# A change to a kernel

A Trainium2 kernel in raw Bass. Each change is traced through the code before it is run; then its result is given, and at the end why.

## The inputs

From the reference program:

~~~python
kernel_name = 'mk_flamingo_gated_d1_seqx_r8_35eb1a'
~~~

The reference program's inputs, by name, type and shape:

~~~text
x: float32 [32, 128, 128]
ctx_1024: float32 [32, 128, 128]
g_xattn: float32 [1]
g_ffn: float32 [1]
L0_ffn_in_proj_w: float32 [384, 128]
L0_ffn_in_proj_b: float32 [384]
L0_ffn_out_proj_w: float32 [128, 128]
L0_ffn_out_proj_b: float32 [128]
L0_ffn_gate_w: float32 [8, 128]
L0_ffn_gate_b: float32 [8]
L0_ffn_expert_w: float32 [8, 128, 128]
L0_ffn_expert_b: float32 [8, 128]
L0_ffn_ln1_w: float32 [128]
L0_ffn_ln1_b: float32 [128]
L0_ffn_ln2_w: float32 [128]
L0_ffn_ln2_b: float32 [128]
~~~

## The kernel

This version passes the check below. Parts that the changes do not touch are left out, as marked.

~~~python
from contextlib import ExitStack
import numpy as np
import concourse.bass as bass
from concourse import mybir
ALU = mybir.AluOpType
ACT = mybir.ActivationFunctionType
AX_X = mybir.AxisListType.X
F32 = mybir.dt.float32
BF16 = mybir.dt.bfloat16
P = 128
B = 32
H = 16
D = P // H
HS = H // 2
NE = 8
HALF = NE // 2
G = 2
W = G * P
GROUPS = B // G
TILES = G * 4
HEADS = 4
RING = 4
PARTS = 3
SLOTS = 7
Q_PART = (0, 1, 0, 1, 0, 1, 2)
K_PART = (0, 1, 2, 0, 1, 2, 0)
STACK = SLOTS + 1
LAG = 13
AV_LAG = LAG + 2
U_COPY = AV_LAG + 4
U_TURN = U_COPY + 1
U_NORM = U_COPY + 2
U_ADD = U_COPY + 3
UNITS = 2 * GROUPS
SEQS = UNITS * G
LAST_TILE = UNITS * TILES
FIRST_SLOT = -3 * TILES
END_SLOT = LAST_TILE + AV_LAG + 8
AHEAD = 4
LATER = 25
LATE_STEP = 12
SCALE = float(D) ** -0.5
EPS = 1e-5
MASKED = -1e30
def gated_block_kernel(nc, x, ctx_in, g_x, g_f, wq_t, wk_t, wv_t, wo_t, bq, bk, bv, bo,
# ... lines 46 to 48 left out
    with es:
        def sb(name, shape, dt=F32):
            return es.enter_context(nc.sbuf_tensor(name, shape, dt))
        def sem(name):
            return es.enter_context(nc.semaphore(name))
# ... lines 54 to 56 left out
        mkq = sb("mkq", [P, P], BF16)
        wq = sb("wq", [P, P]); wk = sb("wk", [P, P]); wv = sb("wv", [P, P]); wo = sb("wo", [P, P])
        wqp = sb("wqp", [P, P]); wkp = sb("wkp", [P, P])
        bqs = sb("bqs", [P, 1]); bks = sb("bks", [P, 1]); bqsc = sb("bqsc", [P, 1])
        bvb = sb("bvb", [P, P]); bob = sb("bob", [P, P])
        gwt = sb("gwt", [P, NE]); gbb = sb("gbb", [P, NE])
        ewt = sb("ewt", [P, NE * P]); ebs = sb("ebs", [G * NE, W])
        l1w = sb("l1w", [P, P]); l1b = sb("l1b", [P, P]); l2w = sb("l2w", [P, P]); l2b = sb("l2b", [P, P])
        l1wc = sb("l1wc", [P, 1]); l1bc = sb("l1bc", [P, 1])
        cost = sb("cost", [P, P]); sint = sb("sint", [P, P])
        gates = sb("gates_in", [P, 2]); tg = sb("tg", [P, 2])
        mhalf = sb("mhalf", [P, G])
        x_all = sb("x_all", [P, B, P]); c_all = sb("c_all", [P, B, P])
        xn2_all = sb("xn2_all", [P, B, P]); att_all = c_all
        qk = [sb(f"qk{i}", [P, HS, 2, W], BF16) for i in range(RING)]
        krow = sb("krow", [P, W], BF16)
        qrow = [sb(f"qrow{i}", [P, W], BF16) for i in range(2)]
        vaug = [sb(f"vaug{i}", [P, G, H, 48]) for i in range(RING)]
        stats = [sb(f"stats{i}", [P, G, 6]) for i in range(2)]; mv = [sb(f"mv{i}", [P, G, 2]) for i in range(2)]
        ve = [sb(f"ve{i}", [P, G]) for i in range(2)]; rstd = [sb(f"rstd{i}", [P, G]) for i in range(2)]
        xp = [sb(f"xp{i}", [P, G, P]) for i in range(2)]; cp = [sb(f"cp{i}", [P, G, P]) for i in range(2)]
        rc = sb("rc", [P, G, P]); rs = sb("rs", [P, G, P]); xr = sb("xr", [P, G, P])
        txr = sb("txr", [P, 2 * W])
        r32 = sb("r32", [P, 2 * W])
        part = [sb(f"part{i}", [P, 2 * PARTS, W], BF16) for i in range(2)]
        nm = [sb(f"nm{i}", [P, H]) for i in range(2)]
        mr = [sb(f"mr{i}", [P, H]) for i in range(2)]
        mst = [[sb(f"mst{y}{i}", [P, P], BF16) for i in range(2)] for y in range(2)]
        mts = [sb(f"mts{i}", [P, P], BF16) for i in range(2)]
        pt = [sb(f"pt{i}", [P, HEADS, P]) for i in range(4)]
        us = [sb(f"us{i}", [P, W]) for i in range(2)]
        rec = [sb(f"rec{i}", [P, H]) for i in range(2)]; ao = [sb(f"ao{i}", [P, P]) for i in range(2)]
        def ps(name, shape, dt=F32):
            return es.enter_context(nc.psum_tensor(name, shape, dt))
        s_bank = [ps(f"s_bank{i}", [P, 512]) for i in range(2)]
        st_bank = [ps(f"st_bank{i}", [P, 512]) for i in range(2)]
        u_bank = [ps(f"u_bank{i}", [P, 512]) for i in range(2)]
        t_bank = ps("t_bank", [P, 512])
        m_bank = ps("m_bank", [P, 512])
        m_bank_b = m_bank[:, :].bitcast(BF16)
        c_idf = sem("identity_loaded"); c_idb = sem("small_identity_loaded"); c_gates = sem("gates_loaded")
        c_tanh = sem("tanh_ready"); c_half = sem("exponent_set"); c_two = sem("expert_bias_zeroed")
        c_mst = sem("max_stacks_set"); c_low = [sem(f"lower_set{i}") for i in range(RING)]; c_val = [sem(f"value_columns_set{i}") for i in range(RING)]
        c_late = sem("later_constants_loaded"); c_l2 = sem("last_norm_gated"); c_w = sem("weights_permuted")
        c_zero = sem("rows_zeroed"); c_mz = sem("max_stacks_zeroed"); c_rows = sem("constant_rows_set"); c_krow = sem("constant_rows_stacked")
        x_in = [sem(f"x_loaded{i}") for i in range(AHEAD)]
        stat = sem("stats"); rstd_s = sem("rstd_steps"); ln = sem("ln_applied"); ln2 = sem("ln_second_applied"); perm = sem("context_permuted")
        rope = sem("rope_steps"); vx = sem("x_values"); vy = sem("y_values")
        tr = sem("transposed"); txr_s = sem("y_inputs_t_copied"); proj = sem("y_qk_projected")
        vproj = sem("y_v_projected"); h0_s = sem("high_parts"); r_s = sem("rests_of_high")
        h1_s = sem("middle_parts"); h2_s = sem("low_parts")
        stk = [sem(f"stacks_written{i}") for i in range(RING)]; sc = sem("scores"); mx = sem("maxima")
        ms = sem("max_split_steps"); mt = sem("max_transposed"); mts_s = sem("max_t_copied")
        mrow = [sem(f"max_rows_written{b}") for b in range(2)]
        st = sem("scores_t"); ex = sem("exponentials"); av_s = sem("av")
        ucopy = sem("u_copied"); ut = sem("u_transposed"); rec_s = sem("reciprocal"); norm = sem("normalised")
        res = sem("x_residual_added"); biased = sem("attention_bias_added")
        def in_x(u):
            return 0 <= u < GROUPS
        def in_y(u):
            return GROUPS <= u < UNITS
        def is_seq(q):
            return 0 <= q < SEQS
        def seq_at(n, delay):
            q, r = divmod(n - delay, 4)
            return q if r == 0 and is_seq(q) else None
        def pair(t, u):
            g = u % GROUPS
            return t[:, g * G:(g + 1) * G, :]
        def one(t, q):
            return t[:, q % B, :]
        def stacked(u):
            return 16 * STACK * (u // RING + 1)
        def high_parts(u):
            return u + 1 if u < GROUPS else 2 * (u + 1) - GROUPS
        def rows_done(u):
            return (u + 1) * G if u < GROUPS else GROUPS * G + u - GROUPS + 1
        def row(sp, dst, src, semaphore):
            n = src.shape[0]
            sp.dma_start(dst, src.rearrange("(o n) -> o n", o=1).broadcast_to([dst.shape[0], n])
                         ).then_inc(semaphore, 16)
        def value_columns(engine, i):
            engine.memset(vaug[i][:, :, :, :], 0.0).then_inc(c_low[i], 1)
            engine.wait_ge(c_low[i], 1)
            engine.memset(vaug[i][:, :, :, 16 + D:17 + D], 1.0).then_inc(c_val[i], 1)
        def load_one(queue, u, dst, src):
            queue.dma_start(pair(dst, u), pair(src.rearrange("b s d -> s b d"), u)).then_inc(x_in[u % AHEAD], 16)
        def load_inputs(sp, u):
            if u >= AHEAD:
                sp.wait_ge(x_in[u % AHEAD], 32 * (u // AHEAD))
            load_one(sp, u, x_all, x)
            load_one(sp, u, c_all, ctx_in)
        def later_constants(sp, first, end):
            whole = ((mqk, mask_qk), (mkq, mask_kq), (wq, wq_t), (wk, wk_t),
                     (wv, wv_t), (wo, wo_t), (gwt, gate_t), (ewt, exp_t),
                     (ebs[0:NE, 0:P], exp_b), (cost, cos_t), (sint, sin_t))
            rows = ((bvb, bv), (bob, bo), (gbb, gate_b), (l1w, ln1w), (l1b, ln1b), (l2w, ln2w), (l2b, ln2b))
            columns = ((l1wc, ln1w), (l1bc, ln1b))
            for i in range(first, end):
                if i < 11:
                    dst, src = whole[i]
                    sp.dma_start(dst[:, :], src).then_inc(c_late, 16)
                elif i < 18:
                    dst, src = rows[i - 11]
                    row(sp, dst[:, :], src, c_late)
                elif i < 20:
                    dst, src = columns[i - 18]
                    sp.dma_start(dst[:, :], src.rearrange("(n o) -> n o", o=1)).then_inc(c_late, 16)
                elif i == LATER - 1:
                    sp.dma_start(ebs[NE:G * NE, P:W], exp_b).then_inc(c_late, 16)
                elif i < LATER - 1:
# ... lines 168 to 172 left out
        def stack_parts(queue, u, last_part):
            i = u % RING
            for slot in range(SLOTS):
                rq, rk = Q_PART[slot], K_PART[slot]
                if max(rq, rk) == last_part:
                    queue.dma_start(qk[i][slot:P:8, :, :, :],
                                    part[u % 2][:, rq:PARTS + rk + 1:PARTS + rk - rq, :]).then_inc(stk[i], 16)
        def sp_attention(sp):
            for s in range(FIRST_SLOT // TILES, UNITS):
                u = s + 2
                if 0 <= u < UNITS:
                    if u >= RING:
                        sp.wait_ge(st, (u - RING + 1) * TILES)
                    sp.dma_start(qk[u % RING][SLOTS:P:8, :, 0, :], qrow[in_y(u)][:, :]).then_inc(stk[u % RING], 16)
                    sp.wait_ge(h0_s, high_parts(u))
                    stack_parts(sp, u, 0)
                    if u >= 1:
# ... lines 190 to 199 left out
        def pool_attention(pool):
            def deviation(u):
                pool.wait_ge(stat, (u + 1) * 4)
                if u >= 2:
                    pool.wait_ge(ln, rows_done(u - 2))
                by = 1.0 / SCALE ** 2 if in_x(u) else 1.0
                pool.tensor_scalar(ve[u % 2][:, :], mv[u % 2][:, :, 1], by, EPS * by,
                                   ALU.mult, ALU.add).then_inc(rstd_s, 1)
                pool.wait_ge(rstd_s, u * 2 + 1)
                pool.tensor_tensor(rstd[u % 2][:, :], ve[u % 2][:, :], mhalf[:, :], ALU.pow).then_inc(rstd_s, 1)
            def second_row(u):
                pool.wait_ge(rstd_s, u * 2 + 2)
                pool.tensor_scalar(one(xn2_all, u * G + 1), one(x_all, u * G + 1), mv[u % 2][:, 1, 0:1],
                                   rstd[u % 2][:, 1:2], ALU.subtract, ALU.mult).then_inc(ln2, 1)
            def permute_context(u):
                pool.wait_ge(x_in[u % AHEAD], 32 * (u // AHEAD + 1))
                if u >= 2:
                    pool.wait_ge(tr, u - 1)
                pool.tensor_copy(cp[u % 2][:, :, :].rearrange("k b (x hs) -> k b x hs", hs=HS),
                                 pair(c_all, u).rearrange("k b (hs x) -> k b x hs", hs=HS)).then_inc(perm, 1)
            def rotate(u, step):
                k = (u - GROUPS) * 4
                pairs = pair(xn2_all, u).rearrange("q b (i e) -> q b i e", e=2)
                rot = rs[:, :, :].rearrange("q b (i e) -> q b i e", e=2)
                sg = sint[:, :].rearrange("q (i e) -> q i e", e=2)
                if step == 0:
                    pool.wait_ge(ln, rows_done(u))
                    pool.wait_ge(ln2, u - GROUPS + 1)
                    pool.wait_ge(rope, k)
                    pool.tensor_tensor(rc[:, :, :], pair(xn2_all, u), cost[:, :].unsqueeze(1).broadcast_to([P, G, P]),
                                       ALU.mult).then_inc(rope, 1)
                elif step <= 2:
                    e = step - 1
                    pool.tensor_tensor(rot[:, :, :, e], pairs[:, :, :, 1 - e],
                                       sg[:, :, e].unsqueeze(1).broadcast_to([P, G, P // 2]),
                                       ALU.mult).then_inc(rope, 1)
                else:
                    pool.wait_ge(rope, k + 3)
                    pool.wait_ge(tr, u)
                    pool.tensor_tensor(xr[:, :, :], rc[:, :, :], rs[:, :, :], ALU.add).then_inc(rope, 1)
            def add_attention_bias(u):
                pool.wait_ge(tr, u + 1)
                pool.tensor_tensor(pair(xn2_all, u), pair(xn2_all, u), bob[:, :].unsqueeze(1).broadcast_to([P, G, P]),
                                   ALU.add).then_inc(biased, 1)
            def middle_part(u):
                pool.wait_ge(r_s, high_parts(u))
                pool.tensor_scalar(part[u % 2][:, 1:2 * PARTS:PARTS, :], r32[:, :].rearrange("c (o t) -> c o t", o=2), 1.0, 0.0,
                                   ALU.mult, ALU.add).then_inc(h1_s, 1)
            def low_part(u):
                pool.wait_ge(h1_s, u + 1)
                pool.tensor_tensor(part[u % 2][:, 2:2 * PARTS:PARTS, :], r32[:, :].rearrange("c (o t) -> c o t", o=2),
                                   part[u % 2][:, 1:2 * PARTS:PARTS, :], ALU.subtract).then_inc(h2_s, 1)
            def max_split(q):
                b = q % 2
                to = mst[q >= B][b][:, :].rearrange("q (half p hs) -> q half p hs", half=2, hs=HS)
                whole = nm[b][:, :].rearrange("q (half hs) -> q half hs", half=2)
                rest = mr[b][:, :].rearrange("q (half hs) -> q half hs", half=2)
                pool.wait_ge(mx, 4 * q + 4)
                if q >= 2:
# ... lines 259 to 266 left out
            def add_residual(q):
                pool.wait_ge(norm, q + 1)
                pool.tensor_tensor(one(x_all, q), one(x_all, q), ao[q % 2][:, :], ALU.add).then_inc(res, 1)
            for n in range(FIRST_SLOT, END_SLOT):
                s, t = divmod(n, TILES)
                if s == LATE_STEP + 1 and t == 0:
                    pool.wait_ge(c_late, 16 * LATER)
                q = seq_at(n, 4)
                if q is not None:
                    max_split(q)
                q = seq_at(n, U_ADD)
                if q is not None and q < B:
                    add_residual(q)
                if in_y(s + 3):
                    if t == 1:
                        second_row(s + 3)
                        rotate(s + 3, 0)
                    if t == 2:
                        rotate(s + 3, 1)
                        rotate(s + 3, 2)
                if 0 <= s + 2 < UNITS:
                    if t == (4 if in_x(s + 2) else 5):
                        middle_part(s + 2)
                    if t == (5 if in_x(s + 2) else 6):
                        low_part(s + 2)
                if in_y(s + 2) and t == 3:
                    add_attention_bias(s + 2)
                if in_y(s + 3) and t == 5:
                    rotate(s + 3, 3)
                if in_y(s + 4) and t == 7:
                    deviation(s + 4)
                if in_x(s + 3):
                    if t == 5:
                        deviation(s + 3)
                    if t == 6:
                        permute_context(s + 3)
        def pe_attention(pe):
            def transpose_inputs(u):
                if in_x(u):
                    pe.wait_ge(ln, (u + 1) * G)
                    pe.wait_ge(perm, u + 1)
                    srcs = [xp[u % 2][:, 0, :], xp[u % 2][:, 1, :], cp[u % 2][:, 0, :], cp[u % 2][:, 1, :]]
                else:
                    pe.wait_ge(rope, (u - GROUPS + 1) * 4)
                    srcs = [xr[:, 0, :], xr[:, 1, :], one(xn2_all, u * G), one(xn2_all, u * G + 1)]
                if u > GROUPS:
                    pe.wait_ge(vy, u - GROUPS)
                elif u >= 1:
                    pe.wait_ge(r_s, high_parts(u - 1))
                for i, a in enumerate(srcs):
                    ins = pe.transpose(t_bank[:, i * P:(i + 1) * P], a, idf[:, :])
                ins.then_inc(tr, 1)
            def project(u):
                pe.wait_ge(txr_s, u - GROUPS + 1)
                pe.matmul(t_bank[:, 0:W], wqp[:, :], txr[:, 0:W], start=True, stop=True)
                pe.matmul(t_bank[:, W:2 * W], wkp[:, :], txr[:, 0:W], start=True, stop=True).then_inc(proj, 1)
            def project_v(u):
                pe.wait_ge(r_s, high_parts(u))
                for b in range(G):
                    ins = pe.matmul(t_bank[:, b * P:(b + 1) * P], txr[:, (G + b) * P:(G + b + 1) * P], wv[:, :],
                                    start=True, stop=True)
                ins.then_inc(vproj, 1)
            def triangle(bank, mask, block, half):
                rows = slice(64 * half, 64 * half + 64)
                outs = slice(64 * block, 64 * block + 64)
                to = bank[outs, :].rearrange("p (j k) -> p j k", j=HEADS)[:, :, outs]
                pe.matmul(to, idb[rows, rows], mask[rows, rows].unsqueeze(1).broadcast_to([64, HEADS, 64]),
                          start=True, stop=False, skip_group_check=True)
            def product(bank, n, j, keys_first, quarters):
                u, t = divmod(n, TILES)
                b, r, half = t // 4, (t % 4) // 2, t % 2
                rows = slice(64 * half, 64 * half + 64)
                q = qk[u % RING][rows, HEADS * r + j, 0, b * P:(b + 1) * P]
                k = qk[u % RING][rows, HEADS * r + j, 1, b * P:(b + 1) * P]
                fixed, moving = (k, q) if keys_first else (q, k)
                to = bank[:, j * P:(j + 1) * P]
                masked = in_y(u)
                for outs in (slice(0, 64), slice(64, P)) if quarters else (slice(0, P),):
                    ins = pe.matmul(to[outs, :], fixed[:, outs], moving,
                                    start=not masked, stop=True, skip_group_check=masked)
                return ins
            def scores(n, m):
                if n is not None:
                    u, t = divmod(n, TILES)
                    if t == 0:
                        pe.wait_ge(stk[u % RING], stacked(u))
                    if n >= 2:
                        pe.wait_ge(mx, n - 1)
                if m is not None:
                    q, t = divmod(m, 4)
                    if t == 0:
                        pe.wait_ge(mrow[q % 2], 16 * (q // 2 + 1))
                    if m >= 2:
                        pe.wait_ge(ex, m - 1)
                mask_n = n is not None and in_y(n // TILES)
                mask_m = m is not None and in_y(m // TILES)
                quarters = n is None or mask_n
                for i in range(2):
                    if mask_n:
# ... lines 366 to 368 left out
                for j in range(HEADS):
                    if n is not None:
                        ins = product(s_bank[n % 2], n, j, False, quarters)
                        if j == HEADS - 1:
                            ins.then_inc(sc, 1)
                    if m is not None:
                        ins = product(st_bank[m % 2], m, j, True, quarters)
                        if j == HEADS - 1:
                            ins.then_inc(st, 1)
            def av(m):
                u, t = divmod(m, TILES)
                b, r, half = t // 4, (t % 4) // 2, t % 2
                pe.wait_ge(ex, m + 1)
                if t == 0:
                    if in_y(u):
                        pe.wait_ge(vy, u - GROUPS + 1)
                    else:
                        pe.wait_ge(vx, u + 1)
                if t % 4 == 0 and m >= TILES:
                    pe.wait_ge(norm, m // 4 - 1)
                for j in range(HEADS):
                    h = 2 * (HEADS * r + j) + half
                    v = vaug[u % RING][:, b, h, 16 * (1 - half):16 * (1 - half) + 32]
                    ins = pe.matmul(u_bank[b][32 * j:32 * j + 32, r * P:(r + 1) * P], v, pt[m % 4][:, j, :],
                                    start=half == 0, stop=half == 1, skip_group_check=True)
                ins.then_inc(av_s, 1)
            def transpose_max(q):
                pe.wait_ge(ms, 4 * q + 4)
                if q >= 1:
                    pe.wait_ge(mts_s, q)
                pe.transpose(m_bank_b[:, 0:P], mst[q >= B][q % 2][:, :], idb[:, :]).then_inc(mt, 1)
            def transpose_u(q):
                pe.wait_ge(ucopy, q + 1)
                for r in range(2):
                    ins = pe.transpose(u_bank[q % 2][:, W + r * P:W + (r + 1) * P], us[q % 2][:, r * P:(r + 1) * P],
                                       idf[:, :])
                ins.then_inc(ut, 1)
            for n in range(FIRST_SLOT, END_SLOT):
                s, t = divmod(n, TILES)
                if n == 0:
                    pe.wait_ge(c_krow, 16 * RING)
                    pe.wait_ge(c_idb, 16)
                if s == LATE_STEP + 2 and t == 0:
                    pe.wait_ge(c_late, 16 * LATER)
                    pe.wait_ge(c_w, 3)
                q = seq_at(n, 6)
                if q is not None:
                    transpose_max(q)
                tile_n = n if 0 <= n < LAST_TILE else None
                tile_m = n - LAG if 0 <= n - LAG < LAST_TILE else None
                if tile_n is not None or tile_m is not None:
                    scores(tile_n, tile_m)
                if 0 <= n - AV_LAG < LAST_TILE:
                    av(n - AV_LAG)
                q = seq_at(n, U_TURN)
                if q is not None:
                    transpose_u(q)
                if in_x(s + 2) and t == 1:
                    transpose_inputs(s + 2)
                if in_y(s + 2):
                    if t == 0:
                        transpose_inputs(s + 2)
                    if t == 2:
                        project(s + 2)
                    if t == 5:
                        project_v(s + 2)
        def act_attention(act):
            def high_part(u):
                if in_x(u):
                    act.wait_ge(tr, u + 1)
                else:
                    act.wait_ge(proj, u - GROUPS + 1)
                if u >= 2:
                    act.wait_ge(stk[(u - 2) % RING], stacked(u - 2))
                if in_x(u):
                    act.activation(part[u % 2][:, 0:2 * PARTS:PARTS, :],
                                   t_bank[:, :].rearrange("c (o t) -> c o t", o=2), ACT.Copy).then_inc(h0_s, 1)
                else:
                    for o, bias in enumerate((bqsc, bks)):
                        act.activation(part[u % 2][:, PARTS * o, :], t_bank[:, o * W:(o + 1) * W], ACT.Identity,
                                       bias=bias[:, :]).then_inc(h0_s, 1)
            def copy_inputs_t(u):
                act.wait_ge(tr, u + 1)
                if u > GROUPS:
                    act.wait_ge(vproj, u - GROUPS)
                act.activation(txr[:, :], t_bank[:, :], ACT.Copy).then_inc(txr_s, 1)
            def values(u):
                act.wait_ge(x_in[u % AHEAD], 32 * (u // AHEAD + 1))
                if u >= RING:
                    act.wait_ge(av_s, (u - RING + 1) * TILES)
                else:
                    act.wait_ge(c_val[u], 1)
                act.activation(vaug[u % RING][:, :, :, 16:16 + D],
                               pair(c_all, u).rearrange("k b (h d) -> k b h d", d=D), ACT.Copy).then_inc(vx, 1)
            def exp(m):
                act.wait_ge(st, m + 1)
                if m >= 4:
                    act.wait_ge(av_s, m - 3)
                act.activation(pt[m % 4][:, :, :].rearrange("k j q -> k (j q)"), st_bank[m % 2][:, :],
                               ACT.Exp).then_inc(ex, 1)
            def copy_max(q):
                act.wait_ge(mt, q + 1)
                if q >= 2:
                    act.wait_ge(mrow[q % 2], 16 * (q // 2))
                act.activation(mts[q % 2][:, :], m_bank_b[:, 0:P], ACT.Copy).then_inc(mts_s, 1)
                act.wait_ge(mts_s, q + 1)
                act.dma_start(qk[(q // G) % RING][SLOTS:P:8, :, 0, (q % G) * P:(q % G + 1) * P],
                              mts[q % 2][:, :]).then_inc(mrow[q % 2], 16)
            def copy_u(q):
                act.wait_ge(av_s, 4 * q + 4)
                if q >= 2:
                    act.wait_ge(ut, q - 1)
                act.activation(us[q % 2][:, :], u_bank[q % 2][:, 0:W], ACT.Copy).then_inc(ucopy, 1)
            for n in range(FIRST_SLOT, END_SLOT):
                s, t = divmod(n, TILES)
                if s == LATE_STEP and t == TILES - 1:
                    act.wait_ge(c_late, 16 * LATER)
                    for dst, src, by in ((wqp, wq, SCALE), (wkp, wk, 1.0)):
                        act.activation(dst[:, :].rearrange("i (half d hs) -> i half d hs", half=2, hs=HS),
                                       src[:, :].rearrange("i (d hs half) -> i half d hs", half=2, hs=HS),
                                       ACT.Copy, scale=by).then_inc(c_w, 1)
                    act.activation(bqsc[:, :], bqs[:, :], ACT.Copy, scale=SCALE).then_inc(c_w, 1)
                    act.wait_ge(c_w, 3)
                q = seq_at(n, 6)
                if q is not None:
                    copy_max(q)
                if 0 <= n - LAG < LAST_TILE:
                    exp(n - LAG)
                q = seq_at(n, U_COPY)
                if q is not None:
                    copy_u(q)
                if in_x(s) and t == 4:
                    values(s)
                if in_x(s + 2) and t == 2:
                    high_part(s + 2)
                if s + 2 == 0 and t == 4:
                    act.wait_ge(h1_s, 1)
                    stack_parts(act, 0, 1)
                if in_y(s + 2):
                    if t == 1:
                        copy_inputs_t(s + 2)
                    if t == 3:
                        high_part(s + 2)
        def dve_attention(dve):
            def statistics(u):
                if in_x(u):
                    dve.wait_ge(x_in[u % AHEAD], 32 * (u // AHEAD + 1))
                else:
                    dve.wait_ge(res, (u - GROUPS + 1) * G)
                if u >= 2:
                    dve.wait_ge(ln, rows_done(u - 2))
                if in_y(u - 2):
                    dve.wait_ge(ln2, u - 2 - GROUPS + 1)
                for b in range(G):
                    dve.bn_stats(stats[u % 2][:, b, :], one(x_all, u * G + b)).then_inc(stat, 1)
                dve.wait_ge(stat, u * 4 + 2)
                for b in range(G):
                    dve.bn_aggr(mv[u % 2][:, b, :], stats[u % 2][:, b, :]).then_inc(stat, 1)
            def normalised(u):
                dve.wait_ge(rstd_s, u * 2 + 2)
                if u >= 2:
                    dve.wait_ge(tr, u - 1)
                for b in range(G):
                    dve.tensor_scalar(xp[u % 2][:, b, :].rearrange("q (x hs) -> q x hs", hs=HS),
                                      one(x_all, u * G + b).rearrange("q (hs x) -> q x hs", hs=HS),
                                      mv[u % 2][:, b, 0:1], rstd[u % 2][:, b:b + 1],
                                      ALU.subtract, ALU.mult).then_inc(ln, 1)
            def first_row(u):
                dve.wait_ge(rstd_s, u * 2 + 2)
                dve.tensor_scalar(one(xn2_all, u * G), one(x_all, u * G), mv[u % 2][:, 0, 0:1],
                                  rstd[u % 2][:, 0:1], ALU.subtract, ALU.mult).then_inc(ln, 1)
            def rest_of_high(u):
                dve.wait_ge(h0_s, high_parts(u))
                if u >= 1:
                    dve.wait_ge(h2_s, u)
                if in_x(u):
                    dve.tensor_tensor(r32[:, :].rearrange("c (o t) -> c o t", o=2),
                                      t_bank[:, :].rearrange("c (o t) -> c o t", o=2),
                                      part[u % 2][:, 0:2 * PARTS:PARTS, :], ALU.subtract).then_inc(r_s, 1)
                else:
                    for o, bias in enumerate((bqsc, bks)):
                        dve.scalar_tensor_tensor(out=r32[:, o * W:(o + 1) * W], in0=t_bank[:, o * W:(o + 1) * W],
                                                 scalar=bias[:, 0:1], in1=part[u % 2][:, PARTS * o, :],
                                                 op0=ALU.add, op1=ALU.subtract).then_inc(r_s, 1)
            def values(u):
                dve.wait_ge(vproj, u - GROUPS + 1)
                dve.wait_ge(av_s, (u - RING + 1) * TILES)
                dve.tensor_tensor(vaug[u % RING][:, :, :, 16:16 + D],
                                  t_bank[:, 0:W].rearrange("k (b h d) -> k b h d", b=G, d=D),
                                  bvb[:, :].rearrange("k (h d) -> k h d", d=D).unsqueeze(1)
                                  .broadcast_to([P, G, H, D]), ALU.add).then_inc(vy, 1)
            def maxima(n):
                q, t = divmod(n, 4)
                r, half = t // 2, t % 2
                dve.wait_ge(sc, n + 1)
                if t == 0 and q >= 2:
                    dve.wait_ge(ms, 4 * (q - 2) + 4)
                first = HS * half + HEADS * r
                dve.tensor_reduce(nm[q % 2][:, first:first + HEADS],
                                  s_bank[n % 2][:, :].rearrange("q (j k) -> q j k", j=HEADS),
                                  AX_X, ALU.max, negate=True).then_inc(mx, 1)
            def normalise(q):
# ... lines 571 to 576 left out
                if q >= B:
                    dve.tensor_tensor(one(att_all, q).rearrange("q (h d) -> q h d", d=D),
                                      view[:, :, 0:D], rb, ALU.mult).then_inc(norm, 1)
                else:
                    if q >= 2:
                        dve.wait_ge(res, q - 1)
# ... lines 583 to 585 left out
            for n in range(FIRST_SLOT, END_SLOT):
                s, t = divmod(n, TILES)
                if n == TILES:
                    dve.wait_ge(c_tanh, 1)
                if s == LATE_STEP + 2 and t == 0:
                    dve.wait_ge(c_late, 16 * LATER)
                    dve.wait_ge(c_w, 3)
                if 0 <= n < LAST_TILE:
                    maxima(n)
                q = seq_at(n, U_NORM)
                if q is not None:
                    normalise(q)
                if in_x(s + 2):
                    if t == 0:
                        normalised(s + 2)
                    if t == 3:
                        rest_of_high(s + 2)
                if in_x(s + 3) and t == 4:
                    statistics(s + 3)
                if n == FIRST_SLOT + 5:
                    value_columns(dve, 0)
                if n == FIRST_SLOT + TILES + 2:
                    value_columns(dve, 1)
                if n == FIRST_SLOT + 2 * TILES + 2:
                    value_columns(dve, 2)
                if in_y(s + 4) and t == 5:
                    statistics(s + 4)
                if in_y(s + 3) and t == 1:
                    first_row(s + 3)
                if in_y(s + 2):
                    if t == 4:
                        rest_of_high(s + 2)
                    if t == 7:
                        values(s + 2)
        def rstd_of(pool, v_in, v_eps, r_out, semaphore, k):
            pool.tensor_scalar(v_eps, v_in, 1.0, EPS, ALU.mult, ALU.add).then_inc(semaphore, 1)
            pool.wait_ge(semaphore, k + 1)
            pool.tensor_tensor(r_out, v_eps, mhalf[:, :], ALU.pow).then_inc(semaphore, 1)
        def two(name, shape):
            return [sb(f"{name}{i}", shape) for i in range(2)]
        zo_t = two("z_att_t", [P, W])
        zh = two("z_h", [P, G, P])
        zst = two("z_stats", [P, G, 6]); zmv = two("z_mv", [P, G, 2]); zve = two("z_ve", [P, G]); zrs = two("z_rstd", [P, G])
        zn = two("z_n", [P, G, P])
        zw = sb("z_nw", [P, G, P]); zx1 = two("z_x1", [P, G, P])
        zx1t = two("z_x1_t", [P, W])
# ... lines 632 to 638 left out
        zsum = two("z_x1_moe", [P, G, P]); zyg = sb("z_gated", [P, G, HALF, P]); zyp = sb("z_gated_pairs", [P, G, HALF // 2, P]); zo = [sb(f"z_o{i}", [P, G, P]) for i in range(4)]
        z_ot = sem("z_att_transposed"); z_otc = sem("z_att_t_copied")
        z_proj = sem("z_projected"); z_h = sem("z_ln1_steps"); z_rs = sem("z_rstd_steps")
        z_n = sem("z_normalised"); z_x1 = sem("z_x1_steps")
        z_nt = sem("z_n_transposed"); z_x1c = sem("z_x1_t_copied"); z_lg = sem("z_logits_ready")
        z_gate = sem("z_gate_steps"); z_exp = sem("z_gate_exp"); z_gt = sem("z_gates_transposed")
        z_gtc = sem("z_gates_t_copied"); z_y = [sem(f"z_experts{k}") for k in range(2)]; z_yg = sem("z_experts_gated"); z_yp = sem("z_gated_pairs_summed"); z_yb = sem("z_expert_bias")
        z_acc = sem("z_accumulated"); z_all = sem("z_all_summed_steps"); z_rs2 = sem("z_rstd2_steps"); z_y2s = sem("z_normalised2")
        z_fin = sem("z_final_steps"); z_xb = sem("z_residual_biased"); z_yw = sem("z_weighted"); z_yo = sem("z_closed_by_vector"); z_out = sem("z_stored"); z_tail = [sem(f"z_tail_stored{i}") for i in range(2)]
        H1 = 1 + 2 * G
        GATE = 11
        ACC = G * HALF
        ALL = 1 + 2 * G
        FIN = 2
        LAST = GROUPS - 1
        def z_steps(body):
            for s in range(GROUPS + 6):
                body(s, s)
        def late(g):
            return int(g == LAST)
        def in_z(c, lag):
            return 0 <= c - lag < GROUPS
        def zpair(t, g):
            return t[:, g * G:(g + 1) * G, :]
        def z_sp(sp):
            def body(s, c):
                if in_z(c, 5) and s - 5 < LAST - 1:
                    sp.wait_ge(z_fin, (s - 4) * FIN)
                    if c > 5:
                        sp.wait_ge(z_out, (s - 5) * 16)
                    sp.dma_start(out.rearrange("b s d -> s b d")[:, (s - 5) * G:(s - 4) * G, :],
                                 zo[(c - 5) % 2][:, :, :]).then_inc(z_out, 16)
            z_steps(body)
            sp.wait_ge(z_out, 16 * (LAST - 1))
        def z_pe(pe):
            def transpose_att(g, gc):
                i = gc % 2
                if gc >= 2:
                    pe.wait_ge(z_x1c, g - 1)
                for b in range(G):
                    ins = pe.transpose(t_bank[:, b * P:(b + 1) * P], one(att_all, g * G + b), idf[:, :])
                ins.then_inc(z_ot, 1)
            def project(g, gc):
                i = gc % 2
                pe.wait_ge(z_otc, g + 1)
                if gc >= 1:
                    pe.wait_ge(z_h, (g - 1) * H1 + 1)
                for b in range(G):
                    dst = m_bank[:, b * P:(b + 1) * P]
                    ins = pe.matmul(dst, zo_t[i][:, b * P:(b + 1) * P], wo[:, :], start=True, stop=True)
                ins.then_inc(z_proj, 1)
            def transpose_n(g, gc):
                i = gc % 2
                pe.wait_ge(z_n, (g + 1) * G)
                pe.wait_ge(z_otc, min(g + 2, GROUPS))
                for b in range(G):
                    ins = pe.transpose(t_bank[:, b * P:(b + 1) * P], zn[i][:, b, :], idf[:, :])
                ins.then_inc(z_nt, 1)
            def logits(g, gc):
                i = gc % 2
                pe.wait_ge(z_x1c, g + 1)
                if gc >= 1:
                    pe.wait_ge(z_gate, (g - 1) * GATE + 1)
                    pe.wait_ge(z_gtc, g)
                for b in range(G):
                    ins = pe.matmul(u_bank[1][:, b * NE:(b + 1) * NE], zx1t[i][:, b * P:(b + 1) * P], gwt[:, :],
                                    start=True, stop=True)
                ins.then_inc(z_lg, 1)
# ... lines 707 to 717 left out
            def gates_t(g, gc):
                i = gc % 2
                pe.wait_ge(z_gate, (g + 1) * GATE)
                pe.transpose(u_bank[1][0:G * NE, W:W + P], zg[i][:, :, :].rearrange("q b e -> q (b e)"), idf[:, :]).then_inc(z_gt, 1)
# ... lines 722 to 733 left out
            def last_gated_sum(g, gc):
                dst = t_bank[:, 0:W]
                pe.wait_ge(z_x1c, GROUPS)
                for e in range(HALF):
                    if e == HALF - 1:
# ... lines 739 to 763 left out
        def z_act(act):
            def copy_att(g, gc):
                i = gc % 2
                act.wait_ge(z_ot, g + 1)
                if gc >= 2:
                    act.wait_ge(z_proj, g - 1)
                act.activation(zo_t[i][:, :], t_bank[:, 0:W], ACT.Copy).then_inc(z_otc, 1)
            def copy_x1(g, gc):
                i = gc % 2
                act.wait_ge(z_nt, g + 1)
                if gc >= 2:
                    act.wait_ge(z_y[1], g - 1)
                act.activation(zx1t[i][:, :], t_bank[:, 0:W], ACT.Identity, bias=l1bc[:, :],
                               scale=l1wc[:, :]).then_inc(z_x1c, 1)
            def normalise2(g, gc):
                act.wait_ge(z_rs2, (g + 1) * 4)
                if gc >= 2:
                    act.wait_ge(z_fin, (g - 2) * FIN + 1)
                for b in range(G):
                    act.activation(zy[gc % 2][:, b, :], zsum[0][:, b, :], ACT.Identity, bias=znb2[:, b:b + 1],
                                   scale=zrs2[0][:, b:b + 1]).then_inc(z_y2s, 1)
            def gates_exp(g, gc):
                act.wait_ge(z_gate, g * GATE + 2)
                for b in range(G):
                    ins = act.activation(zp[:, b, :], zl[:, b, :], ACT.Exp, bias=zm[:, b:b + 1])
                ins.then_inc(z_exp, 1)
            def copy_gates(g, gc):
                i = gc % 2
                act.wait_ge(z_gt, g + 1)
                if gc >= 2:
                    act.wait_ge(z_yb, g - 1)
                act.activation(zgt[i][:, :], u_bank[1][0:G * NE, W:W + P], ACT.Copy).then_inc(z_gtc, 1)
# ... lines 796 to 806 left out
            def gate_last_experts(g, gc):
                i = gc % 2
                act.wait_ge(z_gate, (g + 1) * GATE)
                act.wait_ge(z_y[1], g + 1)
                act.wait_ge(z_yp, g)
                for e in range(HALF):
                    for b in range(G):
                        ins = act.activation(zyg[:, b, e, :], e_bank[b][1][:, e * P:(e + 1) * P], ACT.Copy,
                                             scale=zg[i][:, b, HALF + e:HALF + e + 1])
                    ins.then_inc(z_yg, 1)
# ... lines 817 to 841 left out
        def z_dve(dve):
# ... lines 843 to 853 left out
            def normalise1(g, gc):
                i = gc % 2
                dve.wait_ge(z_rs, (g + 1) * 2)
                if gc >= 2:
                    dve.wait_ge(z_nt, g - 1)
                    dve.wait_ge(z_x1, (g - 2) * 2 + 1)
                for b in range(G):
                    dve.tensor_scalar(zn[i][:, b, :], zh[i][:, b, :], zmv[i][:, b, 0:1], zrs[i][:, b:b + 1],
                                      ALU.subtract, ALU.mult).then_inc(z_n, 1)
            per_seq = [P, G, NE]
            def shift_logits(g, gc):
                k = g * GATE
                dve.wait_ge(z_lg, g + 1)
                dve.tensor_tensor(zl[:, :, :], u_bank[1][:, 0:G * NE].rearrange("q (b e) -> q b e", b=G),
                                  gbb[:, :].unsqueeze(1).broadcast_to(per_seq), ALU.add).then_inc(z_gate, 1)
                dve.wait_ge(z_gate, k + 1)
                dve.tensor_reduce(zm[:, :], zl[:, :, :], AX_X, ALU.max, negate=True).then_inc(z_gate, 1)
# ... lines 871 to 905 left out
            def gated_pairs(g, gc):
                dve.wait_ge(z_yg, g + 1)
                if gc >= 1:
                    dve.wait_ge(z_yb, g)
                dve.tensor_tensor(zyp[:, :, :, :], zyg[:, :, 0:HALF // 2, :], zyg[:, :, HALF // 2:HALF, :],
                                  ALU.add).then_inc(z_yp, 1)
# ... lines 912 to 927 left out
            def weigh(g):
                i = late(g)
                dve.wait_ge(z_all, (g + 1) * ALL)
                for b in range(G):
                    dve.scalar_tensor_tensor(out=zyc[i][:, b, :], in0=zsum[i][:, b, :], scalar=zmv2[i][:, b, 0:1],
                                             in1=l2w[:, :], op0=ALU.subtract, op1=ALU.mult).then_inc(z_yw, 1)
            def close(g):
                i = late(g)
                dve.wait_ge(z_rs2, (LAST - 1) * 4 + (i + 1) * 2)
                dve.wait_ge(z_yw, (i + 1) * G)
                dve.wait_ge(z_xb, GROUPS)
                for b in range(G):
                    dve.scalar_tensor_tensor(out=zo[2 + i][:, b, :], in0=zyc[i][:, b, :], scalar=zrs2[i][:, b:b + 1],
                                             in1=one(x_all, g * G + b), op0=ALU.mult, op1=ALU.add).then_inc(z_yo, 1)
# ... lines 942 to 984 left out
            def factor1(g, gc):
                i = gc % 2
                pool.wait_ge(z_h, (g + 1) * H1)
                if gc >= 2:
                    pool.wait_ge(z_n, (g - 1) * G)
                rstd_of(pool, zmv[i][:, :, 1], zve[i][:, :], zrs[i][:, :], z_rs, g * 2)
# ... lines 991 to 1013 left out
        ROW_ZEROS = 3
        ROW_SETS = 10
# ... lines 1016 to 1031 left out
        def _(pool):
# ... lines 1033 to 1035 left out
            for t in mst[1]:
                for half in range(2):
                    pool.memset(t[0:64, 64 * half + 32:64 * half + 40], 1.0).then_inc(c_mst, 1)
            value_columns(pool, 3)
            pool.wait_ge(c_mst, 4)
            pool.wait_ge(c_half, 1)
            pool_attention(pool)
# ... lines 1043 to 1050 left out
        def _(pe):
            pe.wait_ge(c_idf, 16)
            pe_attention(pe)
            pe.wait_ge(norm, SEQS)
            pe.wait_ge(mts_s, SEQS)
            z_pe(pe)
        @block.scalar
        def _(act):
            load_one(act, 0, c_all, ctx_in)
            for k, g in enumerate((g_x, g_f)):
                row(act, gates[:, k:k + 1], g, c_gates)
            load_one(act, 1, c_all, ctx_in)
            act.wait_ge(c_gates, 32)
            act.activation(tg[:, :], gates[:, :], ACT.Tanh).then_inc(c_tanh, 1)
            act_attention(act)
            act.wait_ge(norm, SEQS)
            z_act(act)
        @block.vector
        def _(dve):
# ... lines 1070 to 1074 left out
            for half in range(2):
                dve.memset(krow[64 * half:64 * half + 24, :], 1.0).then_inc(c_rows, 1)
                for b in range(G):
                    dve.memset(krow[64 * half + 32:64 * half + 40, b * P + 64:(b + 1) * P], MASKED).then_inc(c_rows, 1)
                    dve.memset(qrow[1][64 * half + 32:64 * half + 40, b * P:b * P + 64], 1.0).then_inc(c_rows, 1)
            dve_attention(dve)
            dve.wait_ge(biased, GROUPS)
            z_dve(dve)
def kernel(**inputs):
# ... lines 1084 to 1088 left out
    def rows_dh(w):
        return w.reshape((H, D) + w.shape[1:]).swapaxes(0, 1).reshape(w.shape)
    inv_freq = (1.0 / np.float32(10000.0) ** (np.arange(0, D, 2, dtype=np.float32) / np.float32(D))).astype(np.float32)
    angle = np.arange(P, dtype=np.float32)[:, None] * inv_freq[None, :]
    cos_t = np.tile(np.repeat(np.cos(angle), 2, axis=1), (1, H)).astype(np.float32)
    sign = np.tile(np.array([-1.0, 1.0], np.float32), D // 2)
    sin_t = np.tile(np.repeat(np.sin(angle), 2, axis=1) * sign, (1, H)).astype(np.float32)
# ... lines 1096 to 1110 left out
    for name, value in arrays.items():
        value = np.ascontiguousarray(value)
        feed[name] = value
        aps.append(nc.dram_tensor(name, value.shape, mybir.dt.from_np(value.dtype), kind="ExternalInput").ap())
    aps.append(nc.dram_tensor("out", (B, P, P), F32, kind="ExternalOutput").ap())
# ... lines 1116 to 1118 left out
~~~

## The check

Each version is built for the chip and then run in the instruction-level simulator with its race detector on. The run must end, and the outputs must be finite and agree with the reference within bounds. A version can fail by a data race, a semaphore race, a deadlock, NaN or inf, wrong values, a read of memory that it has not written, or a refusal by the build. The simulator fills memory that was never written with NaN and refuses most reads of bytes that still belong to an earlier tile. The race detector takes semaphore waits and drains, with what follows from them, as order. Queue order serves between TensorE's matmuls and transposes, except in the row-tile case below; on another engine it does not order a compute instruction's write after an earlier compute instruction's read, whatever the distance. It also counts as data races, when nothing orders them, two engines on one PSUM bank and 32-partition quadrant, reads included; two matmuls from different row tiles of one tiling mode into one bank and quadrant; and two Pool instructions in which different Q7 cores both read or both write the same 16 partitions, the cores being counted from each operand's start partition. A wait on an engine's compute instruction covers its earlier compute instructions. Most reads of SBUF or PSUM bytes last written under another tensor's name are refused, padding included.

## Change 1, to the kernel above

~~~diff
--- before.py
+++ after.py
@@ -28,9 +28,10 @@
 LAG = 13
 AV_LAG = LAG + 2
 U_COPY = AV_LAG + 4
-U_TURN = U_COPY + 1
-U_NORM = U_COPY + 2
-U_ADD = U_COPY + 3
+U_TURN = U_COPY + 2
+U_NORM = U_COPY + 3
+U_ADD = U_COPY + 4
+VALUES = 5
 UNITS = 2 * GROUPS
 SEQS = UNITS * G
 LAST_TILE = UNITS * TILES
@@ -71,7 +72,7 @@
         qk = [sb(f"qk{i}", [P, HS, 2, W], BF16) for i in range(RING)]
         krow = sb("krow", [P, W], BF16)
         qrow = [sb(f"qrow{i}", [P, W], BF16) for i in range(2)]
-        vaug = [sb(f"vaug{i}", [P, G, H, 48]) for i in range(RING)]
+        vaug = [sb(f"vaug{i}", [P, G, H, 48]) for i in range(VALUES)]
         stats = [sb(f"stats{i}", [P, G, 6]) for i in range(2)]; mv = [sb(f"mv{i}", [P, G, 2]) for i in range(2)]
         ve = [sb(f"ve{i}", [P, G]) for i in range(2)]; rstd = [sb(f"rstd{i}", [P, G]) for i in range(2)]
         xp = [sb(f"xp{i}", [P, G, P]) for i in range(2)]; cp = [sb(f"cp{i}", [P, G, P]) for i in range(2)]
@@ -96,7 +97,7 @@
         m_bank_b = m_bank[:, :].bitcast(BF16)
         c_idf = sem("identity_loaded"); c_idb = sem("small_identity_loaded"); c_gates = sem("gates_loaded")
         c_tanh = sem("tanh_ready"); c_half = sem("exponent_set"); c_two = sem("expert_bias_zeroed")
-        c_mst = sem("max_stacks_set"); c_low = [sem(f"lower_set{i}") for i in range(RING)]; c_val = [sem(f"value_columns_set{i}") for i in range(RING)]
+        c_mst = sem("max_stacks_set"); c_low = [sem(f"lower_set{i}") for i in range(VALUES)]; c_val = [sem(f"value_columns_set{i}") for i in range(VALUES)]
         c_late = sem("later_constants_loaded"); c_l2 = sem("last_norm_gated"); c_w = sem("weights_permuted")
         c_zero = sem("rows_zeroed"); c_mz = sem("max_stacks_zeroed"); c_rows = sem("constant_rows_set"); c_krow = sem("constant_rows_stacked")
         x_in = [sem(f"x_loaded{i}") for i in range(AHEAD)]
@@ -285,15 +286,15 @@
                         rotate(s + 3, 1)
                         rotate(s + 3, 2)
                 if 0 <= s + 2 < UNITS:
-                    if t == (4 if in_x(s + 2) else 5):
+                    if t == (4 if in_x(s + 2) else 6):
                         middle_part(s + 2)
-                    if t == (5 if in_x(s + 2) else 6):
+                    if t == (5 if in_x(s + 2) else 7):
                         low_part(s + 2)
                 if in_y(s + 2) and t == 3:
                     add_attention_bias(s + 2)
                 if in_y(s + 3) and t == 5:
                     rotate(s + 3, 3)
-                if in_y(s + 4) and t == 7:
+                if in_y(s + 4) and t == 4:
                     deviation(s + 4)
                 if in_x(s + 3):
                     if t == 5:
@@ -309,9 +310,7 @@
                 else:
                     pe.wait_ge(rope, (u - GROUPS + 1) * 4)
                     srcs = [xr[:, 0, :], xr[:, 1, :], one(xn2_all, u * G), one(xn2_all, u * G + 1)]
-                if u > GROUPS:
-                    pe.wait_ge(vy, u - GROUPS)
-                elif u >= 1:
+                if u >= 1:
                     pe.wait_ge(r_s, high_parts(u - 1))
                 for i, a in enumerate(srcs):
                     ins = pe.transpose(t_bank[:, i * P:(i + 1) * P], a, idf[:, :])
@@ -321,9 +320,9 @@
                 pe.matmul(t_bank[:, 0:W], wqp[:, :], txr[:, 0:W], start=True, stop=True)
                 pe.matmul(t_bank[:, W:2 * W], wkp[:, :], txr[:, 0:W], start=True, stop=True).then_inc(proj, 1)
             def project_v(u):
-                pe.wait_ge(r_s, high_parts(u))
-                for b in range(G):
-                    ins = pe.matmul(t_bank[:, b * P:(b + 1) * P], txr[:, (G + b) * P:(G + b + 1) * P], wv[:, :],
+                pe.wait_ge(mts_s, (u - 2) * G)
+                for b in range(G):
+                    ins = pe.matmul(m_bank[:, W + b * P:W + (b + 1) * P], txr[:, (G + b) * P:(G + b + 1) * P], wv[:, :],
                                     start=True, stop=True)
                 ins.then_inc(vproj, 1)
             def triangle(bank, mask, block, half):
@@ -388,7 +387,7 @@
                     pe.wait_ge(norm, m // 4 - 1)
                 for j in range(HEADS):
                     h = 2 * (HEADS * r + j) + half
-                    v = vaug[u % RING][:, b, h, 16 * (1 - half):16 * (1 - half) + 32]
+                    v = vaug[u % VALUES][:, b, h, 16 * (1 - half):16 * (1 - half) + 32]
                     ins = pe.matmul(u_bank[b][32 * j:32 * j + 32, r * P:(r + 1) * P], v, pt[m % 4][:, j, :],
                                     start=half == 0, stop=half == 1, skip_group_check=True)
                 ins.then_inc(av_s, 1)
@@ -396,6 +395,8 @@
                 pe.wait_ge(ms, 4 * q + 4)
                 if q >= 1:
                     pe.wait_ge(mts_s, q)
+                if q % G == 0 and in_y(q // G + 2):
+                    pe.wait_ge(vy, q // G + 2 - GROUPS + 1)
                 pe.transpose(m_bank_b[:, 0:P], mst[q >= B][q % 2][:, :], idb[:, :]).then_inc(mt, 1)
             def transpose_u(q):
                 pe.wait_ge(ucopy, q + 1)
@@ -411,9 +412,6 @@
                 if s == LATE_STEP + 2 and t == 0:
                     pe.wait_ge(c_late, 16 * LATER)
                     pe.wait_ge(c_w, 3)
-                q = seq_at(n, 6)
-                if q is not None:
-                    transpose_max(q)
                 tile_n = n if 0 <= n < LAST_TILE else None
                 tile_m = n - LAG if 0 <= n - LAG < LAST_TILE else None
                 if tile_n is not None or tile_m is not None:
@@ -423,15 +421,14 @@
                 q = seq_at(n, U_TURN)
                 if q is not None:
                     transpose_u(q)
-                if in_x(s + 2) and t == 1:
+                if 0 <= s + 2 < UNITS and t == 1:
                     transpose_inputs(s + 2)
-                if in_y(s + 2):
-                    if t == 0:
-                        transpose_inputs(s + 2)
-                    if t == 2:
-                        project(s + 2)
-                    if t == 5:
-                        project_v(s + 2)
+                q = seq_at(n, 5)
+                if q is not None:
+                    transpose_max(q)
+                if in_y(s + 2) and t == 3:
+                    project(s + 2)
+                    project_v(s + 2)
         def act_attention(act):
             def high_part(u):
                 if in_x(u):
@@ -454,11 +451,11 @@
                 act.activation(txr[:, :], t_bank[:, :], ACT.Copy).then_inc(txr_s, 1)
             def values(u):
                 act.wait_ge(x_in[u % AHEAD], 32 * (u // AHEAD + 1))
-                if u >= RING:
-                    act.wait_ge(av_s, (u - RING + 1) * TILES)
+                if u >= VALUES:
+                    act.wait_ge(av_s, (u - VALUES + 1) * TILES)
                 else:
                     act.wait_ge(c_val[u], 1)
-                act.activation(vaug[u % RING][:, :, :, 16:16 + D],
+                act.activation(vaug[u % VALUES][:, :, :, 16:16 + D],
                                pair(c_all, u).rearrange("k b (h d) -> k b h d", d=D), ACT.Copy).then_inc(vx, 1)
             def exp(m):
                 act.wait_ge(st, m + 1)
@@ -505,9 +502,9 @@
                     act.wait_ge(h1_s, 1)
                     stack_parts(act, 0, 1)
                 if in_y(s + 2):
-                    if t == 1:
+                    if t == 2:
                         copy_inputs_t(s + 2)
-                    if t == 3:
+                    if t == 4:
                         high_part(s + 2)
         def dve_attention(dve):
             def statistics(u):
@@ -552,9 +549,9 @@
                                                  op0=ALU.add, op1=ALU.subtract).then_inc(r_s, 1)
             def values(u):
                 dve.wait_ge(vproj, u - GROUPS + 1)
-                dve.wait_ge(av_s, (u - RING + 1) * TILES)
-                dve.tensor_tensor(vaug[u % RING][:, :, :, 16:16 + D],
-                                  t_bank[:, 0:W].rearrange("k (b h d) -> k b h d", b=G, d=D),
+                dve.wait_ge(av_s, (u - VALUES + 1) * TILES)
+                dve.tensor_tensor(vaug[u % VALUES][:, :, :, 16:16 + D],
+                                  m_bank[:, W:2 * W].rearrange("k (b h d) -> k b h d", b=G, d=D),
                                   bvb[:, :].rearrange("k (h d) -> k h d", d=D).unsqueeze(1)
                                   .broadcast_to([P, G, H, D]), ALU.add).then_inc(vy, 1)
             def maxima(n):
@@ -608,15 +605,17 @@
                     value_columns(dve, 1)
                 if n == FIRST_SLOT + 2 * TILES + 2:
                     value_columns(dve, 2)
-                if in_y(s + 4) and t == 5:
+                if n == FIRST_SLOT + 3 * TILES + 2:
+                    value_columns(dve, 4)
+                if in_y(s + 4) and t == 3:
                     statistics(s + 4)
                 if in_y(s + 3) and t == 1:
                     first_row(s + 3)
                 if in_y(s + 2):
                     if t == 4:
+                        values(s + 2)
+                    if t == 5:
                         rest_of_high(s + 2)
-                    if t == 7:
-                        values(s + 2)
         def rstd_of(pool, v_in, v_eps, r_out, semaphore, k):
             pool.tensor_scalar(v_eps, v_in, 1.0, EPS, ALU.mult, ALU.add).then_inc(semaphore, 1)
             pool.wait_ge(semaphore, k + 1)
~~~

### Trace

1. The diff, hunk by hunk.
 - Constants: U_TURN, U_NORM and U_ADD become 21, 22 and 23 (U_COPY is 19); VALUES = 5 is new.
 - `vaug`, `c_low` and `c_val` grow from 4 to 5 entries.
 - Pool: y `middle_part` moves to t = 6, `low_part` to t = 7, y `deviation(s + 4)` from t = 7 to t = 4.
 - PE `transpose_inputs`: the `vy` wait goes; `r_s` alone guards `t_bank`.
 - PE `project_v`: output moves to `m_bank` columns 256 to 511; the wait becomes `mts_s`.
 - PE `av`: index is `u % VALUES`.
 - PE `transpose_max`: gains a `vy` wait, and moves to delay 5 and later in the slot.
 - PE loop: `transpose_inputs` at t = 1 for all units; `project` and `project_v` at t = 3.
 - ACT: `values` uses VALUES; `copy_inputs_t` moves to t = 2, y `high_part` to t = 4.
 - DVE `values`: uses VALUES and reads `m_bank`.
 - DVE loop: `value_columns(dve, 4)` added; y `statistics(s + 4)` moves from t = 5 to t = 3; `values` at t = 4, `rest_of_high` at t = 5.

2. Delays. `copy_u(q)` is at n = 4q+19, `transpose_u(q)` at 4q+21, `normalise(q)` at 4q+22, `add_residual(q)` at 4q+23. AV of sequence q' starts at n = 4q'+15 and waits `norm` for q'-1, met by `normalise(q'-2)` at 4q'+14, one slot earlier. For q = 63, `normalise` is at 274; the loop ends at 278. No circular wait here. `normalise` is partly left out, so its hidden waits are not judged.

3. Is the fifth value buffer set before it is read? `value_columns(dve, 4)` runs at n = -24+24+2 = 2 and ends in `then_inc(c_val[i], 1)`. ACT `values(4)` at n = 36 takes the else branch, `act.wait_ge(c_val[u], 1)`, and PE waits `vx`. The ones column 16+D = 24 and zero padding are written under the name vaug4. For u = 5 the wait is `av_s` 8, all of unit 0, which used vaug0. For u = 16 it is 96, all of unit 11, and 11 % 5 = 16 % 5 = 1. The ring closes.

4. Can `m_bank` be touched by two engines at once? The Trainium skill's PSUM page says that two engines on one bank and quadrant collide, reads included, even at disjoint columns. `project_v(u)` is at n = 8(u-2)+3. The previous transpose is q = 2(u-2)-1 at t = 1; the wait `pe.wait_ge(mts_s, (u - 2) * G)` covers its ACT copy. For u = 16 that is 28, given by copies 0 to 27. DVE waits `vproj`, so its read follows the ACT read. The next transpose, q = 28 at t = 5, waits `vy` 1, so it follows the DVE read, and ACT's next copy follows `mt`. For u = 31, q = 58 waits `vy` 16; q = 60 gives unit 32, not in y, and has no wait to make. These accesses are ordered.

5. Bank bits: `project_v` uses `start=True, stop=True` on each matmul, and the transposes overwrite, so no sum is left open. bf16 bytes 0 to 255 and fp32 bytes 1024 to 2047 are disjoint.

6. Does `t_bank` lose an order with the removed `vy` wait? The y `values` no longer reads it. `transpose_inputs(17)` waits `r_s` for high_parts(16) = 18, both DVE reads, which themselves waited `h0_s` 18, both ACT reads. `project` waits `txr_s`, the ACT copy. `txr` is rewritten only after `vproj`. Closed.

7. The moved `statistics`. Which call comes first on DVE around the x to y border? In x the call is `if in_x(s + 3) and t == 4: statistics(s + 3)`; in y it is `if in_y(s + 4) and t == 3: statistics(s + 4)`.
 - First trips: s = -3 gives unit 0, s = -2 unit 1, in order, up to s = 11 giving unit 14 at n = 92.
 - At s = 12: in_y(16) holds, so unit 16 is called at t = 3, n = 99. in_x(15) also holds, so unit 15 is called at t = 4, n = 100.
 Formerly the y call was at t = 5, after unit 15. The order of 15 and 16 is now reversed on that queue.

8. Does the reversed order matter to the counts? Each `statistics` call makes four increments of `stat`: two `bn_stats`, two `bn_aggr`. After units 0 to 14 the count is 60. In `statistics(16)` the waits before the writes are `res` 2 (residuals 0 and 1, at Pool slots 23 and 27) and `ln` rows_done(14) = 30, given by `normalised(14)` at s = 12, t = 0; both are satisfiable. `in_y(14)` is false. The two `bn_stats` then raise `stat` to 62. Next is `dve.wait_ge(stat, u * 4 + 2)` = 66.

9. Could anything else supply the missing four? In the printed lines only `statistics` increments `stat`, and all of it is on DVE. The missing four increments are those of unit 15, queued on DVE at n = 100, behind this wait. The other engines only read `stat`, in Pool's `deviation`. DVE therefore stops at 62 with 66 required, on every schedule.

10. Pool shows the same reversal: `deviation(16)` at s = 12, t = 4 waits `stat` 68, ahead of `deviation(15)` at t = 5. Pool stops as well. PE at n = 102 needs `mx` 101, which DVE will not give, since `maxima(99)` was its last, so PE and then ACT stall.

11. Could a race be met before n = 99? Up to there, the changed parts in action are the delays, the moved `transpose_max` and the value ring. `transpose_max(q)` keeps its `ms` and `mts_s` waits, and its added `vy` wait first arises at q = 28, n = 117. `project_v` first arises at n = 115. Steps 2 and 3 leave no open access in that span.

12. Forecast: the new `m_bank` sharing and five-deep ring are ordered, but moving y `statistics` ahead of the x call at s = 12 puts unit 16 before unit 15, and DVE waits for increments queued behind its own wait. This is certain and precedes anything the y phase could raise, so the version should stop in a deadlock.

Verdict before the run: it deadlocks (chance of passing: 2 in 100).

### Result

The version deadlocked.

~~~text
DeadlockException: Deadlock detected!
simulate(): machine quiescent with 7 timeline(s) still parked — deadlock:
  Core 0: DVE waits for an instruction of its own.
  Core 0: DVE is stuck at I-11383 (BNStatsAggregate, kernel.py:523): stats (Sem128) is 62 and must be >= 66. DVE I-11383 (BNStatsAggregate, kernel.py:523) would add 1, but DVE is stuck at it; 65 more instructions would add to it.
  Core 0: PE is stuck at I-3803 (EventSemaphore, just before kernel.py:344): maxima (Sem149) is 100 and must be >= 101. DVE I-11387 (TensorReduce, kernel.py:564) would add 1, but comes 3 instructions after I-11383, where DVE is stuck; 155 more instructions would add to it.
  Core 0: ACT is stuck at I-9447 (EventSemaphore, just before kernel.py:464): scores_t (Sem155) is 89 and must be >= 90. PE I-3811 (Matmult, kernel.py:344) would add 1, but comes 8 instructions after I-3803, where PE is stuck; 166 more instructions would add to it.
  Core 0: PL is stuck at I-999 (EventSemaphore, just before kernel.py:207): stats (Sem128) is 62 and must be >= 68. DVE I-11383 (BNStatsAggregate, kernel.py:523) would add 1, but DVE is stuck at it; 65 more instructions would add to it.
  Core 0: SP is stuck at I-296 (DMACopy, kernel.py:179): low_parts (Sem143) is 14 and must be >= 15. PL I-1004 (TensorTensor, kernel.py:251) would add 1, but comes 3 instructions after I-999, where PL is stuck; 17 more instructions would add to it.
~~~

## Trying a fix

Steps 7 to 10 found this: `stat` (Sem128) is 62 against 66 on DVE and 68 on Pool. A repair can place the unit 16 calls after those of unit 15 on both queues. DVE slot t = 4 follows the x call in the code; Pool needs t = 6.

~~~diff
--- before.py
+++ after.py
@@ -295,5 +295,5 @@
                 if in_y(s + 3) and t == 5:
                     rotate(s + 3, 3)
-                if in_y(s + 4) and t == 4:
+                if in_y(s + 4) and t == 6:
                     deviation(s + 4)
                 if in_x(s + 3):
@@ -608,5 +608,5 @@
                 if n == FIRST_SLOT + 3 * TILES + 2:
                     value_columns(dve, 4)
-                if in_y(s + 4) and t == 3:
+                if in_y(s + 4) and t == 4:
                     statistics(s + 4)
                 if in_y(s + 3) and t == 1:
~~~

At s = 12, DVE raises `stat` to 64 for unit 15 and then to 68 for unit 16; Pool calls `deviation(15)` at t = 5 and `deviation(16)` at t = 6. Both calls stay earlier than in the kernel above, and all waits on `ln`, `ln2` and `res` remain. The main risk is the y phase, which has not run yet: the `m_bank` sharing and left-out waits could hide a second fault. The printed orders close, so a pass is likely. Chance of passing: 88 in 100.

The patched version passed the check.

The pass confirms the order 15 before 16 on both queues; the patched version was not run on a chip. It cures the fault and gives up one slot of the DVE move and two of Pool's. Neither hunk was tested alone. "Pool needs t = 6" is too narrow: in the printed code 6 is the earliest slot that works without reordering the calls, and the kernel above used `t == 7`. Another place would be the x calls, moved earlier.

## Why change 1 failed

The deciding rule comes from the code: a wait on a cumulative count computed from the unit number, such as `u * 4 + 2`, assumes that the units are issued in order. Before the change, t = 5 on DVE and t = 7 on Pool kept the y calls behind the x calls of the same `s`.

The Pool move breaks the rule by itself. With `stat` supplied but `deviation(16)` still first, `rstd_s` would be 30 + 1 = 31, and the wait asks for `u * 2 + 1` = 33 (not run).

A chip would hang too (not run); the Trainium skill's page on debugging hangs lists unsatisfiable semaphore waits as a cause.

The trace in hindsight. Steps 7 to 9 decided it, and step 10's figures also agree with the message. Steps 2 and 9 kept to printed lines and said so. The patched version settles, for the simulator, that the `m_bank` sharing, the five value buffers and the later `t_bank` guard draw no objection, as steps 3 to 6 found. Step 10 saw Pool's reversal but tied it only to the missing `stat`; it is a deadlock by itself.

To carry over. When a change moves a per-unit call to another slot of the loop and two phases issue it under different conditions, list the units in queue order at the border between the phases. Test each cumulative wait against that order, on every engine that got the move.
